# A change to a kernel

A Trainium2 kernel in raw Bass. Each change is traced through the code before it is run; then its result is given, and at the end why.

## The inputs

The reference program's inputs, by name, type and shape:

~~~text
x: float32 [8, 512, 2048]
itok_B_3_7: int32 [8]
L0_cond_weight: float32 [8, 2048, 2048]
L0_ffn_W_res: float32 [16, 2048]
L0_ffn_W_pre: float32 [4, 2048]
L0_ffn_W_post: float32 [4, 2048]
L0_ffn_H_res_base: float32 [4, 4]
L0_ffn_H_pre_base: float32 [4]
L0_ffn_H_post_base: float32 [4]
L0_ffn_gate: float32 [1]
L0_ffn_W_branch: float32 [512, 512]
~~~

## The kernel

This version passes the check below. Parts that the changes do not touch are left out, as marked.

~~~python
from contextlib import ExitStack
import numpy as np
import concourse.bass as bass
from concourse import mybir
F32 = mybir.dt.float32
F32R = mybir.dt.float32r
I32 = mybir.dt.int32
ACT = mybir.ActivationFunctionType
ALU = mybir.AluOpType
AX = mybir.AxisListType.X
P = 128
BATCHES, TOKENS, DIM = 8, 512, 2048
ADAPTERS = 8
STREAMS = 4
C = DIM // STREAMS
TILES = TOKENS // P
CHUNKS = DIM // P
UNIT_CHUNKS = 2
PASS_UNITS = CHUNKS // UNIT_CHUNKS
UNITS = STREAMS * PASS_UNITS
LO_SLOTS = 4
HI_SLOTS = 4
AHEAD = 2
NRES = STREAMS * STREAMS
NLOGIT = NRES + 2 * STREAMS
GATE = NLOGIT
MIX_PAIRS = TILES * 2
OUT_SLOTS = 4
RMS_EPS = 1.1920929e-07
TAU = 0.1
BLOCKS = 2
FAST = 24
FIRST_X = 3
CONSTANTS_AT = 6
WARM_UP = 40
TURN_AT = {True: (0, 1, 2, 3), False: (1, 5, 8, 11)}
PROJECT_AT = {True: (1, 2, 3, 4), False: (4, 8, 11, 15)}
SPLIT_AT = {True: (0, 0, 1, 1), False: (1, 3, 4, 6)}
GATHER_AT = 5
RMS_AT = 0
STATS_AT = 3
BLOCK_AT = (3, 12)
PAIRS = FAST * 6
PAIRS_AT = {4: 20, 5: 20, 6: 20, 7: 20, 8: 10, 9: 17, 10: 20, 11: 17,
            13: 10, 14: 19, 15: 23, 16: 20, 17: 8, 18: 23, 19: 19, 20: 22}
FINAL_AT = 21
PRE_AT = (8, 13, 17, 24)
PRE_T_AT = (10, 15, 23, 27)
PRE_SPLIT_AT = (11, 16, 24, 28)
Y_AT = (13, 18, 25, 28)
MIX_TERMS = STREAMS + 1
MIX_AT = {21: 3, 22: 4, 23: 4, 24: 2, 25: 4, 26: 3, 27: 3, 28: 3, 29: 3, 30: 3, 31: 3, 33: 1, 34: 4}
MIX_AT_LAST = {21: 3, 22: 4, 23: 4, 24: 3, 25: 4, 26: 4, 27: 4, 28: 4, 29: 4, 30: 4, 31: 2}
RESIDUAL_AT = (14, 15, 16, 17, 24, 25, 27, 29)
assert sum(PAIRS_AT.values()) == BLOCKS * PAIRS
assert sum(MIX_AT.values()) == sum(MIX_AT_LAST.values()) == MIX_PAIRS * MIX_TERMS
def mix_plan(last):
    terms, plan = 0, {}
    for U, count in (MIX_AT_LAST if last else MIX_AT).items():
        plan[U] = [divmod(k, MIX_TERMS) for k in range(terms, terms + count)]
        terms += count
    return plan
def stores_at(last):
    return {q: U for U, steps in mix_plan(last).items() for q, j in steps if j == MIX_TERMS - 1}
ASKS, DONES = 9, 10
END_VECTOR = (((0, 0), (0, 1)), ((1, 0), (1, 1)), ((2, 0), (2, 1)), ((3, 0),))
END_TENSOR = ((0, 2), (1, 2), (2, 2), (3, 1), (3, 2))
END_GPSIMD_TERMS = TILES * STREAMS - 2
ROWMAX, LOG, SUM, COLMAX, A, B, INV = range(7)
def build(nc, xt, xn, wt, ids, wall, base, wb, out):
    ctx = ExitStack()
    with ctx:
        def sb(name, shape, dt=F32):
            return ctx.enter_context(nc.sbuf_tensor(name, shape, dt))
        def ps(name, shape):
            return ctx.enter_context(nc.psum_tensor(name, shape, F32))
        def sem(name):
            return ctx.enter_context(nc.semaphore(name))
        def raw_and_low(name, shape):
            place = nc.sbuf_base
            raw = sb(name + "_raw", shape)
            assert nc.sbuf_base - place == int(np.prod(shape[1:])) * 4
            return raw, nc.alloc_sbuf_tensor_at(name + "_lo", shape, F32R, offset=place)
# ... lines 84 to 87 left out
        cond = sb("cond", [P, 2, STREAMS, TILES, C])
        piece = sb("piece", [P, OUT_SLOTS, 2, C])
# ... lines 90 to 100 left out
        logit = sb("logit", [P, TILES, NLOGIT])
        kern = sb("kern", [P, TILES * NRES])
# ... lines 103 to 113 left out
        y_ps = [ps(f"y_ps{i}", [P, C]) for i in range(2)]
# ... lines 115 to 126 left out
        acc_free = sem("acc_free")
        turn_done = sem("turn_done")
        cond_hi_ready, cond_lo_ready = sem("cond_hi_ready"), sem("cond_lo_ready")
        project_done = sem("project_done")
        logit_copied, logit_gathered = sem("logit_copied"), sem("logit_gathered")
        stats_read = sem("stats_read")
        act_ask, act_done = sem("act_ask"), sem("act_done")
        gate_exp, gate_ready = sem("gate_exp"), sem("gate_ready")
        pre_ready, pre_turned = sem("pre_ready"), sem("pre_turned")
        pre_hi_ready, pre_lo_ready = sem("pre_hi_ready"), sem("pre_lo_ready")
        y_ready = sem("y_ready")
        pre_weighed, pre_copied = sem("pre_weighed"), sem("pre_copied")
        y_weighed, base_added = sem("y_weighed"), sem("base_added")
        matrix_ready, diagonal_ready = sem("matrix_ready"), sem("diagonal_ready")
        terms_ready, terms_added = sem("terms_ready"), sem("terms_added")
        summed, summed_copied = sem("summed"), sem("summed_copied")
        step = sem("step")
        mixed = sem("mixed")
        residual_in = [sem(f"residual_in{i}") for i in range(OUT_SLOTS)]
        stored = [sem(f"stored{i}") for i in range(OUT_SLOTS)]
        block = ctx.enter_context(nc.Block())
        def wait_unit(eng, b, unit):
            n, u = divmod(unit, PASS_UNITS)
            if isinstance(b, int) and b * UNITS + unit < 0:
                return
            if u < PASS_UNITS - 1:
                eng.wait_ge(unit_done, (b * STREAMS + n) * (PASS_UNITS - 1) + u + 1)
            else:
                eng.wait_ge(acc_done, (b * STREAMS + n + 1) * TILES)
        def turned_jobs(plan, n, at):
            return [k for k, when in enumerate(plan[n == 0]) if when == at]
        def batches(eng, body, ending):
            for b in range(BATCHES):
                body(b, b % 2, b > 0)
            ending()
        @block.sync
        def _(sp):
            def index(value):
                return value if isinstance(value, int) else sp.snap(value)
            def adapter_of(b):
                return sp.value_load(ids[0:1, bass.ds(b, 1)], min_val=0, max_val=ADAPTERS - 1)
            def load_weights(adapter, b, unit):
                slot = unit % LO_SLOTS
                place = index(adapter * UNITS + unit % UNITS)
                wait_unit(sp, b, unit - LO_SLOTS)
                sp.dma_start(w_raw[:, slot, :, :],
                             wt[bass.ds(place, 1), :, :]
                             .rearrange("a p (k c) -> (a p) k c", k=UNIT_CHUNKS)
                             ).then_inc(w_in[slot], 16)
            def load_x(b, u):
                place = index(b * PASS_UNITS + u)
                wait_unit(sp, b - 1, 3 * PASS_UNITS + u)
                sp.dma_start(x_raw[:, 2 * u:2 * u + 2, :],
                             xt[bass.ds(place, 1), :, :]
                             .rearrange("a p (k s) -> (a p) k s", k=UNIT_CHUNKS)
                             ).then_inc(x_in[u], 16)
            def load_last_residual(q):
                wait_unit(sp, BATCHES - 1, 3 * PASS_UNITS + q)
                sp.dma_start(end_out[:, 2 * q:2 * q + 2, :], rows(xn, (BATCHES - 1) * MIX_PAIRS + q)
                             ).then_inc(x_in[q], 16)
            def ending():
                store(BATCHES - 2, MIX_PAIRS - 1)
                load_last_residual(MIX_PAIRS - 1)
                for q in range(MIX_PAIRS):
                    t, p = divmod(q, 2)
                    streams = [(t, 2 * p), (t, 2 * p + 1)]
                    for n, group in enumerate(END_VECTOR):
                        if group[0] in streams:
                            sp.wait_ge(mixed, 1 + (BATCHES - 1) * MIX_PAIRS + n + 1)
                    for n, stream in enumerate(END_TENSOR):
                        if stream in streams:
                            sp.wait_ge(summed_copied, n + 1)
                    if q == MIX_PAIRS - 1:
                        sp.wait_ge(mixed, 1 + (BATCHES - 1) * MIX_PAIRS + len(END_VECTOR) + 1)
                    elif p == 1:
                        sp.wait_ge(terms_added, (t + 1) * STREAMS)
                    sp.dma_start(rows(out, (BATCHES - 1) * MIX_PAIRS + q),
                                 end_out[:, 2 * q:2 * q + 2, :]).then_inc(stored[q % OUT_SLOTS], 16)
            def rows(t, place):
                return t[bass.ds(place, 1), :, :].rearrange("a p (s c) -> (a p) s c", s=2)
            def store(c, q):
                sp.wait_ge(mixed, 1 + c * MIX_PAIRS + q + 1)
                sp.dma_start(rows(out, c * MIX_PAIRS + q), piece[:, q % OUT_SLOTS, :, :]
                             ).then_inc(stored[q % OUT_SLOTS], 16)
            def body(b, parity, end):
                last = isinstance(b, int) and b == BATCHES - 1
                adapter = adapter_of(b)
                if not end:
                    for u in range(PASS_UNITS):
                        load_x(b, u)
                        if u < AHEAD + 2:
                            load_weights(adapter, b, u)
                        if u == 0:
                            sp.dma_start(base_sb[:], base.to_broadcast([P, NLOGIT + 1])
                                         ).then_inc(base_in, 16)
                    sp.dma_start(wall_raw, wall).then_inc(wall_in, 16)
                    sp.dma_start(wb_raw, wb).then_inc(wb_in, 16)
                else:
                    load_x(b, PASS_UNITS - 1)
                for U in range(UNITS):
                    unit = U + AHEAD + 1
                    if unit < UNITS and (end or U > 0):
                        load_weights(adapter, b, unit)
                    if not last:
                        if unit == UNITS - 1:
                            following = adapter_of(b + 1)
                        if unit >= UNITS:
                            load_weights(following, b, unit)
                    for q in range(MIX_PAIRS):
                        slot, use = q % OUT_SLOTS, q // OUT_SLOTS
                        if b > 1 and stores_at(False)[q] + 1 == U + UNITS:
                            store(b - 2, q)
                        if end and stores_at(last)[q] + 1 == U:
                            store(b - 1, q)
                        if end and U == RESIDUAL_AT[q]:
                            place = index((b - 1) * MIX_PAIRS + q)
                            if use > 0:
                                sp.wait_ge(stored[slot], ((b - 1) * 2 + 1) * 16)
                            sp.dma_start(piece[:, slot, :, :], rows(xn, place)
                                         ).then_inc(residual_in[slot], 16)
                    if not last and U > 3 * PASS_UNITS:
                        load_x(b + 1, U - 3 * PASS_UNITS - 1)
                    if last and U > 3 * PASS_UNITS:
                        load_last_residual(U - 3 * PASS_UNITS - 1)
            batches(sp, body, ending)
            for slot in range(OUT_SLOTS):
                sp.wait_ge(stored[slot], BATCHES * 2 * 16)
        @block.gpsimd
        def _(pool):
            nc.gpsimd.memset(ident[:], 0.0).then_inc(ident_zero, 1)
            pool.wait_ge(ident_zero, 1)
            nc.gpsimd.affine_select(out=ident[:], in_=ident[:], compare_op=ALU.not_equal,
                                    fill=1.0, base=0, pattern=[[-1, P]],
                                    channel_multiplier=1).then_inc(ident_ready, 1)
            def ending():
                first_tile = (BATCHES - 1) * TILES
                def pre_low(t):
                    pool.wait_ge(pre_hi_ready, first_tile + t + 1)
                    pool.wait_ge(pre_copied, t + 1)
                    nc.gpsimd.tensor_tensor(xpre_t[:, 1, :], xpre[:],
                                            xpre_t[:, 0, :].bitcast(F32), ALU.subtract
                                            ).then_inc(pre_lo_ready, 1)
                def add_y(t):
                    for i in range(STREAMS):
                        plane = t * STREAMS + i
                        pool.wait_ge(x_in[plane // 2], (BATCHES + 1) * 16)
                        pool.wait_ge(y_weighed, plane + 1)
                        nc.gpsimd.tensor_tensor(end_out[:, plane, :], end_out[:, plane, :],
                                                end_term[:, i, t, :], ALU.add
                                                ).then_inc(base_added, 1)
                def mix_stream(t):
                    plane = (t + 1) * STREAMS - 1
                    pool.wait_ge(base_added, plane + 1)
                    for j in range(min(STREAMS, END_GPSIMD_TERMS - t * STREAMS)):
                        pool.wait_ge(terms_ready, t * STREAMS + j + 1)
                        if j > 0:
                            pool.wait_ge(terms_added, t * STREAMS + j)
                        nc.gpsimd.tensor_tensor(end_out[:, plane, :], end_out[:, plane, :],
                                                end_term[:, j, t, :], ALU.add
                                                ).then_inc(terms_added, 1)
                pre_low(0)
                for t in range(TILES):
                    if t + 1 < TILES:
                        pre_low(t + 1)
                    add_y(t)
                for t in range(TILES):
                    mix_stream(t)
            ending()
        @block.scalar
        def _(act):
            nc.scalar.preload_act_table_set("natural_log_exp_and_others")
            def w_high(b, unit):
                act.wait_ge(w_in[unit % LO_SLOTS],
                            (b * (UNITS // LO_SLOTS) + unit // LO_SLOTS + 1) * 16)
                wait_unit(act, b, unit - HI_SLOTS)
                nc.scalar.activation(w_hi[:, unit % HI_SLOTS, :, :],
                                     w_raw[:, unit % LO_SLOTS, :, :], ACT.Copy
                                     ).then_inc(w_hi_ready, 1)
            def x_high(b, u):
                act.wait_ge(x_in[u], (b + 1) * 16)
                ks = slice(2 * u, 2 * u + 2)
                nc.scalar.activation(x_hi[:, ks, :], x_raw[:, ks, :], ACT.Copy
                                     ).then_inc(x_hi_ready, 1)
            def evacuate(b, parity, n, t):
                done = (b * STREAMS + n) * TILES + t + 1
                act.wait_ge(acc_done, done)
                if n == 0 and t == 0 and not (isinstance(b, int) and b == 0):
                    act.wait_ge(stats_read, b)
                if n == 0 and not (isinstance(b, int) and b < 2):
                    act.wait_ge(mixed, 1 + (b - 1) * MIX_PAIRS)
                nc.scalar.activation(cond[:, parity, n, t, :], acc[t][:], ACT.Copy
                                     ).then_inc(cond_ready, 1)
                act.wait_ge(cond_ready, done)
                nc.scalar.activation(acc[t][:], acc[t][:], ACT.Square,
                                     accum_out=ssq[:, t, n:n + 1]).then_inc(acc_free, 1)
            def tile_of_previous_pass(b, parity, n, t):
                if n > 0:
                    evacuate(b, parity, n - 1, t)
                else:
                    evacuate(b - 1, 1 - parity, STREAMS - 1, t)
            def ending():
                b, c = BATCHES, BATCHES - 1
                first_tile, job = c * TILES, (BATCHES * STREAMS - 1) * TILES
                asks, dones = c * ASKS, c * DONES
                def weigh(o, i, weight, signal):
                    nc.scalar.activation(o, i, ACT.Copy, scale=weight).then_inc(signal, 1)
                def split_pre(t):
                    act.wait_ge(pre_turned, first_tile + t + 1)
                    if t > 0:
                        act.wait_ge(y_ready, first_tile + t)
                    nc.scalar.activation(xpre_t[:, 0, :], y_ps[t % 2][:], ACT.Copy
                                         ).then_inc(pre_hi_ready, 1)
                    if t > 0:
                        act.wait_ge(pre_lo_ready, first_tile + t)
                    nc.scalar.activation(xpre[:], y_ps[t % 2][:], ACT.Copy
                                         ).then_inc(pre_copied, 1)
                def weigh_streams(t):
                    for j in range(STREAMS):
                        weigh(end_term[:, j, t, :], end_c[:, j, t, :],
                              logit[:, t, NRES + j:NRES + j + 1], pre_weighed)
                def weigh_y(t):
                    act.wait_ge(y_ready, first_tile + t + 1)
                    for i in range(STREAMS):
                        weigh(end_term[:, i, t, :], acc[t][:],
                              logit[:, t, NRES + STREAMS + i:NRES + STREAMS + i + 1], y_weighed)
                def mix_weight(t, i, j):
                    return kern[:, t * NRES + i * STREAMS + j:][:, 0:1]
                def diagonal(n, j):
                    t, i = END_TENSOR[n]
                    weigh(end_diagonal[:, n, j * P:(j + 1) * P], ident[:],
                          mix_weight(t, i, j), diagonal_ready)
                def term(t, j):
                    if j == 0:
                        act.wait_ge(base_added, (t + 1) * STREAMS)
                    weigh(end_term[:, j, t, :], end_c[:, j, t, :], mix_weight(t, 3, j),
                          terms_ready)
                def copy_sum(n):
                    t, i = END_TENSOR[n]
                    act.wait_ge(summed, n + 1)
                    nc.scalar.activation(end_out[:, t * STREAMS + i, :], end_bank[n][:], ACT.Copy
                                         ).then_inc(summed_copied, 1)
                act.wait_ge(acc_done, job + TILES)
                nc.scalar.activation(cond[:, 1, STREAMS - 1, TILES - 1, :], acc[TILES - 1][:],
                                     ACT.Copy).then_inc(cond_ready, 1)
                for k in range(C // P):
                    act.wait_ge(turn_done, job + k + 1)
                    if k == 1:
                        act.wait_ge(y_ready, first_tile)
                    else:
                        act.wait_ge(project_done, job + max(0, k - 1))
                    nc.scalar.activation((cond_t, xpre_t)[k % 2][:, 0, :],
                                         (turn_ps, y_ps[0])[k % 2][:], ACT.Copy
# ... lines 379 to 387 left out
                answer_log_step(asks, 0)
                act.wait_ge(mixed, 1 + c * MIX_PAIRS)
                weigh_streams(0)
                for t in range(TILES):
# ... lines 392 to 407 left out
            def split_turned(job):
                act.wait_ge(turn_done, job + 1)
                if not (isinstance(job, int) and job == 0):
                    act.wait_ge(project_done, job)
                nc.scalar.activation(cond_t[:, 0, :], turn_ps[:], ACT.Copy
                                     ).then_inc(cond_hi_ready, 1)
            def answer(asked, o, i, func, scale=1.0):
                act.wait_ge(act_ask, asked)
                nc.scalar.activation(o, i, func, scale=scale).then_inc(act_done, 1)
            def copy_logits(b):
                act.wait_ge(project_done, b * STREAMS * TILES)
                nc.scalar.activation(xpre[0:2 * NLOGIT, :], logit_ps[0:2 * NLOGIT, :],
                                     ACT.Copy).then_inc(logit_copied, 1)
            def answer_rms(asks, dones):
                answer(asks + 1, vec[:, 1, 0:TILES], vec[:, 0, 0:TILES], ACT.Ln)
                act.wait_ge(act_done, dones + 1)
                nc.scalar.activation(vec[:, 2, 0:TILES], vec[:, 1, 0:TILES], ACT.Exp,
                                     scale=-0.5).then_inc(act_done, 1)
            def answer_softmaxes(asks):
                heads = logit[:, :, NRES:NLOGIT]
                answer(asks + 2, heads, heads, ACT.Exp)
            def answer_log_step(asks, k):
                ask = asks + (3 if k == 0 else 6)
                if k > 0:
                    answer(ask, vec[:, LOG, :], vec[:, SUM, :], ACT.Ln)
                    ask = ask + 1
                answer(ask, work[:], work[:], ACT.Exp)
                answer(ask + 1, vec[:, LOG, :], vec[:, SUM, :], ACT.Ln)
                answer(ask + 2, work[:], work[:], ACT.Exp)
            def body(b, parity, end):
                last = isinstance(b, int) and b == BATCHES - 1
                if not end:
                    for u in range(FIRST_X):
                        x_high(b, u)
                        if u < AHEAD:
                            w_high(b, u)
                asks, dones = (b - 1) * ASKS, (b - 1) * DONES
                for U in range(UNITS):
                    n, u = divmod(U, PASS_UNITS)
                    if u == 0 and (n > 0 or end):
                        tile_of_previous_pass(b, parity, n, TILES - 1)
                    if U + AHEAD < UNITS:
                        w_high(b, U + AHEAD)
                    elif not last:
                        w_high(b + 1, U + AHEAD - UNITS)
                    for k in turned_jobs(SPLIT_AT, n, u):
                        if n > 0 or end:
                            split_turned((b * STREAMS + n - 1) * TILES + k)
                    if end and U == RMS_AT:
                        answer_rms(asks, dones)
                    if end and U == STATS_AT - 1:
                        copy_logits(b)
                    if end and U < 2:
                        x_high(b, PASS_UNITS - 2 + U)
                    if not last and U >= 3 * PASS_UNITS + 2:
                        x_high(b + 1, U - 3 * PASS_UNITS - 2)
                    if not end and U + AHEAD in range(FIRST_X, PASS_UNITS):
                        x_high(b, U + AHEAD)
                    if not end and U == CONSTANTS_AT:
                        act.wait_ge(wall_in, 16)
                        nc.scalar.activation(wall_sb[:, :, 0:NLOGIT], wall_raw, ACT.Copy
                                             ).then_inc(const_hi, 1)
                        act.wait_ge(wb_in, 16)
                        nc.scalar.activation(wb_sb[:, 0, :, :], wb_raw, ACT.Copy
                                             ).then_inc(const_hi, 1)
                        act.wait_ge(base_in, 16)
                        nc.scalar.activation(gate[:, 0:1], base_sb[:, GATE:GATE + 1], ACT.Exp,
                                             scale=-1.0).then_inc(gate_exp, 1)
                    if end and U == STATS_AT:
                        answer_softmaxes(asks)
                    if end and U in BLOCK_AT:
                        answer_log_step(asks, BLOCK_AT.index(U))
                    for t in range(TILES):
                        if end and U == PRE_SPLIT_AT[t]:
                            act.wait_ge(pre_turned, (b - 1) * TILES + t + 1)
                            if t > 0:
                                act.wait_ge(y_ready, (b - 1) * TILES + t)
                            nc.scalar.activation(xpre_t[:, 0, :], y_ps[t % 2][:], ACT.Copy
                                                 ).then_inc(pre_hi_ready, 1)
                    if u == PASS_UNITS - 1:
                        for t in range(TILES - 1):
                            evacuate(b, parity, n, t)
            batches(act, body, ending)
        @block.vector
        def _(dve):
            term_written, count = [0, 0], [0]
            def w_low(b, unit):
                dve.wait_ge(w_hi_ready, b * UNITS + unit + 1)
                lo, hi = unit % LO_SLOTS, unit % HI_SLOTS
                nc.vector.tensor_tensor(w_lo[:, lo, :, :], w_raw[:, lo, :, :],
                                        w_hi[:, hi, :, :].bitcast(F32), ALU.subtract
                                        ).then_inc(w_lo_ready, 1)
            def x_low(b, u):
                dve.wait_ge(x_hi_ready, b * PASS_UNITS + u + 1)
                ks = slice(2 * u, 2 * u + 2)
                nc.vector.tensor_tensor(x_lo[:, ks, :], x_raw[:, ks, :],
                                        x_hi[:, ks, :].bitcast(F32), ALU.subtract
                                        ).then_inc(x_lo_ready, 1)
            def constants():
                dve.wait_ge(const_hi, 2)
                nc.vector.tensor_tensor(wall_sb[:, :, NLOGIT:2 * NLOGIT], wall_raw,
                                        wall_sb[:, :, 0:NLOGIT].bitcast(F32), ALU.subtract
                                        ).then_inc(const_ready, 1)
                nc.vector.tensor_tensor(wb_sb[:, 1, :, :], wb_raw,
                                        wb_sb[:, 0, :, :].bitcast(F32), ALU.subtract
                                        ).then_inc(const_ready, 1)
                dve.wait_ge(ident_ready, 1)
                nc.vector.tensor_tensor(pair_sum[:], ident[0:2 * NLOGIT, 0:NLOGIT],
                                        ident[0:2 * NLOGIT, NLOGIT:2 * NLOGIT], ALU.add
                                        ).then_inc(const_ready, 1)
                dve.wait_ge(gate_exp, 1)
                nc.vector.tensor_scalar(gate[:, 1:2], gate[:, 0:1], 1.0, None, ALU.add
                                        ).then_inc(gate_ready, 1)
                dve.wait_ge(gate_ready, 1)
                nc.vector.reciprocal(gate[:, 1:2], gate[:, 1:2]).then_inc(gate_ready, 1)
                dve.wait_ge(gate_ready, 2)
                nc.vector.tensor_scalar(gate[:, 2:3], gate[:, 1:2], -1.0, 1.0, ALU.mult,
                                        ALU.add).then_inc(mixed, 1)
                dve.wait_ge(mixed, 1)
            def turned_low(job):
                dve.wait_ge(cond_hi_ready, job + 1)
                nc.vector.tensor_tensor(cond_t[:, 1, :], turn_ps[:],
                                        cond_t[:, 0, :].bitcast(F32), ALU.subtract
                                        ).then_inc(cond_lo_ready, 1)
            def body(b, parity, end, alone=False):
# ... lines 533 to 535 left out
                def mark(ins):
                    ins.then_inc(step, 1)
                    count[0] += 1
                    return count[0]
                def after(number):
                    dve.wait_ge(step, number)
                def link(ins):
                    after(mark(ins))
                asked = [0, 0]
                def ask(ins, dones=1):
                    ins.then_inc(act_ask, 1)
                    asked[1] += dones
                    dve.wait_ge(act_done, c * DONES + asked[1])
                tt, reduce = nc.vector.tensor_tensor, nc.vector.tensor_reduce
                by_row = "p (t i j) -> p t i j"
# ... lines 551 to 558 left out
                def small(k):
                    return vec[:, k, :].rearrange("p (t i) -> p t i", i=STREAMS)
                def over_rows(k):
                    return small(k).unsqueeze(3).to_broadcast([P, TILES, STREAMS, STREAMS])
                def over_columns(k):
                    return small(k).unsqueeze(2).to_broadcast([P, TILES, STREAMS, STREAMS])
                def mean_square():
                    dve.wait_ge(acc_free, b * STREAMS * TILES)
                    link(reduce(vec[:, 0, 0:TILES], ssq[:], AX, ALU.add))
                    nc.vector.tensor_scalar(vec[:, 0, 0:TILES], vec[:, 0, 0:TILES], 1.0 / DIM,
                                            RMS_EPS, ALU.mult, ALU.add).then_inc(act_ask, 1)
                    asked[1] += 2
                def statistics():
                    dve.wait_ge(act_done, c * DONES + asked[1])
                    ms, r0, t = vec[:, 0, 0:TILES], vec[:, 2, 0:TILES], vec[:, 4, 0:TILES]
                    link(tt(t, r0, r0, ALU.mult))
# ... lines 575 to 591 left out
                def softmaxes():
                    dve.wait_ge(act_done, c * DONES + asked[1] - 1)
                    link(reduce(head, heads, AX, ALU.add))
                    link(nc.vector.reciprocal(vec[:, A, 0:2 * TILES], vec[:, A, 0:2 * TILES]))
                    link(tt(heads, heads, head_b, ALU.mult))
                def log_step(k):
# ... lines 598 to 606 left out
                    link(reduce(small(ROWMAX), source, AX, ALU.max))
                    tt(work_r, source, over_rows(ROWMAX), ALU.subtract).then_inc(act_ask, 1)
                    asked[1] += 1
                    if k == 0:
                        softmaxes()
                    dve.wait_ge(act_done, c * DONES + asked[1])
                    ask(reduce(small(SUM), work_r, AX, ALU.add))
                    link(tt(vec[:, ROWMAX, :], vec[:, ROWMAX, :], vec[:, LOG, :], ALU.add))
# ... lines 615 to 640 left out
                def final_matrix():
                    after(chain[1])
                    link(tt(kern_r, work_r, over_rows(A), ALU.mult))
                    link(nc.vector.tensor_scalar(kern[:], kern[:], gate[:, 1:2], None, ALU.mult))
                    diagonal = kern[:].rearrange("p (t f) -> p t f", f=NRES)[
                        :, :, 0:NRES:STREAMS + 1]
                    ins = nc.vector.tensor_scalar(diagonal, diagonal, gate[:, 2:3], None, ALU.add)
                    if not alone:
                        link(ins)
                    else:
                        ins.then_inc(matrix_ready, 1)
                        dve.wait_ge(matrix_ready, 1)
                weighed = [0]
                def pre_term(t, j):
                    if t > 0 and j == 0:
                        dve.wait_ge(pre_turned, c * TILES + t)
                    weight = logit[:, t, NRES + j:NRES + j + 1]
                    source = cond[:, 1 - parity, j, t, :]
                    if j == 0:
                        weighed[0] = mark(nc.vector.tensor_scalar(xpre[:], source, weight, None,
                                                                  ALU.mult))
                        return
                    after(weighed[0])
                    ins = nc.vector.scalar_tensor_tensor(
                        out=xpre[:], in0=source, scalar=weight, in1=xpre[:],
                        op0=ALU.mult, op1=ALU.add)
                    if j < STREAMS - 1:
                        weighed[0] = mark(ins)
                    else:
                        ins.then_inc(pre_ready, 1)
                def pre_low(t):
                    dve.wait_ge(pre_hi_ready, c * TILES + t + 1)
                    nc.vector.tensor_tensor(xpre_t[:, 1, :], y_ps[t % 2][:],
                                            xpre_t[:, 0, :].bitcast(F32), ALU.subtract
                                            ).then_inc(pre_lo_ready, 1)
                def mix_term(c, side, q, j):
                    (t, p), slot = divmod(q, 2), q % OUT_SLOTS
                    if j == 0:
                        dve.wait_ge(residual_in[slot], (c * 2 + q // OUT_SLOTS + 1) * 16)
                    for s in range(2):
                        i = 2 * p + s
                        if j < STREAMS:
                            source = cond[:, side, j, t, :]
                            weight = kern[:, t * NRES + i * STREAMS + j:][:, 0:1]
                        else:
                            source = y_ps[t % 2][:]
                            weight = logit[:, t, NRES + STREAMS + i:][:, 0:1]
                            if s == 0:
                                dve.wait_ge(y_ready, c * TILES + t + 1)
                        if j > 0:
                            after(term_written[s])
                        ins = nc.vector.scalar_tensor_tensor(
                            out=piece[:, slot, s, :], in0=source, scalar=weight,
                            in1=piece[:, slot, s, :], op0=ALU.mult, op1=ALU.add)
                        if j == STREAMS and s == 1:
                            ins.then_inc(mixed, 1)
                        else:
                            term_written[s] = mark(ins)
                def share_ending():
                    for k in range(C // P):
                        job = (BATCHES * STREAMS - 1) * TILES + k
                        parts = (cond_t, xpre_t)[k % 2]
                        dve.wait_ge(cond_hi_ready, job + 1)
                        nc.vector.tensor_tensor(parts[:, 1, :], (turn_ps, y_ps[0])[k % 2][:],
                                                parts[:, 0, :].bitcast(F32), ALU.subtract
                                                ).then_inc(cond_lo_ready, 1)
                        if k == 2:
                            mean_square()
                    statistics()
                    for k in range(BLOCKS):
                        log_step(k)
                        scale_pairs(PAIRS)
                    final_matrix()
                    def add_term(t, i, j):
                        plane = end_out[:, t * STREAMS + i, :]
                        return nc.vector.scalar_tensor_tensor(
                            out=plane, in0=end_c[:, j, t, :],
                            scalar=kern[:, t * NRES + i * STREAMS + j:][:, 0:1],
                            in1=plane, op0=ALU.mult, op1=ALU.add)
                    for group in END_VECTOR:
                        dve.wait_ge(base_added, max(t * STREAMS + i for t, i in group) + 1)
                        written = {}
                        for j in range(STREAMS):
                            for stream in group:
# ... lines 725 to 727 left out
                                if j == STREAMS - 1 and stream == group[-1]:
                                    ins.then_inc(mixed, 1)
                                else:
                                    written[stream] = mark(ins)
                    dve.wait_ge(terms_added, END_GPSIMD_TERMS)
                    for k in range(END_GPSIMD_TERMS, TILES * STREAMS):
                        ins = add_term(TILES - 1, STREAMS - 1, k % STREAMS)
                        if k < TILES * STREAMS - 1:
                            link(ins)
                        else:
                            ins.then_inc(mixed, 1)
                if alone:
                    share_ending()
# ... lines 741 to 746 left out
                for U in range(UNITS):
# ... lines 748 to 770 left out
                        if U == PRE_SPLIT_AT[t]:
                            pre_low(t)
                    if U in BLOCK_AT:
                        log_step(BLOCK_AT.index(U))
                    if U in PRE_AT and U < FINAL_AT:
                        for j in range(STREAMS):
                            scale_pairs(1)
                            pre_term(PRE_AT.index(U), j)
                        scale_pairs(PAIRS_AT[U] - STREAMS)
                    else:
                        scale_pairs(PAIRS_AT.get(U, 0))
                    if U == FINAL_AT:
                        final_matrix()
                    steps = mix_plan(last).get(U, ())
                    for place, (q, j) in enumerate(steps):
                        if U in PRE_AT and place < STREAMS:
                            pre_term(PRE_AT.index(U), place)
                        mix_term(c, 1 - parity, q, j)
                    if U in PRE_AT and U > FINAL_AT:
                        for j in range(len(steps), STREAMS):
                            pre_term(PRE_AT.index(U), j)
                    if b > 1:
                        for q, j in mix_plan(False).get(U + UNITS, ()):
                            mix_term(c - 1, parity, q, j)
            batches(dve, body, lambda: body(BATCHES, 0, True, alone=True))
        @block.tensor
        def _(pe):
            def half_unit(b, U, half):
                n, u = divmod(U, PASS_UNITS)
                if not half:
                    pe.wait_ge(w_lo_ready, b * UNITS + U + 1)
                if n == 0 and not half:
                    pe.wait_ge(x_lo_ready, b * PASS_UNITS + u + 1)
                for t in range(half * TILES // 2, (half + 1) * TILES // 2):
                    if u == 0 and not (n == 0 and isinstance(b, int) and b == 0):
                        pe.wait_ge(acc_free, (b * STREAMS + n - 1) * TILES + t + 1)
                    rows = slice(t * P, (t + 1) * P)
                    for k in range(UNIT_CHUNKS):
# ... lines 809 to 817 left out
                if half and u < PASS_UNITS - 1:
                    mm.then_inc(unit_done, 1)
            def turn(source, plane_job, k):
                if k == 0:
                    pe.wait_ge(cond_ready, plane_job + TILES)
                if not (isinstance(plane_job, int) and plane_job + k == 0):
                    pe.wait_ge(cond_lo_ready, plane_job + k)
                for t in range(TILES):
                    mm = nc.tensor.transpose(turn_ps[:, t * P:(t + 1) * P],
                                             source[:, t, k * P:(k + 1) * P], ident[:])
                mm.then_inc(turn_done, 1)
            def project(n, k, job, parts=cond_t):
                pe.wait_ge(cond_lo_ready, job + 1)
                chunk = n * (C // P) + k
                nc.tensor.matmul(logit_ps[0:2 * NLOGIT, :], wall_sb[:, chunk, :],
                                 parts[:, 0, :], start=(chunk == 0), stop=False,
                                 skip_group_check=True)
                mm = nc.tensor.matmul(logit_ps[0:NLOGIT, :], wall_sb[:, chunk, 0:NLOGIT],
                                      parts[:, 1, :], start=False, stop=(chunk == CHUNKS - 1),
                                      skip_group_check=True)
                mm.then_inc(project_done, 1)
            def gather(b):
                pe.wait_ge(logit_copied, b)
                for t in range(TILES):
                    mm = nc.tensor.matmul(turn_ps[:, t * NLOGIT:(t + 1) * NLOGIT],
                                          xpre[0:2 * NLOGIT, t * P:(t + 1) * P], pair_sum[:],
                                          start=True, stop=True)
                mm.then_inc(logit_gathered, 1)
            def turn_pre(c, t):
                tile = c * TILES + t
                pe.wait_ge(pre_ready, tile + 1)
                pe.wait_ge(mixed, 1 + c * MIX_PAIRS + max(0, t - 1) * 2)
                for k in range(C // P):
                    cols = slice(k * P, (k + 1) * P)
                    mm = nc.tensor.transpose(y_ps[t % 2][:, cols], xpre[:, cols], ident[:])
                mm.then_inc(pre_turned, 1)
            def branch(c, t, bank):
                pe.wait_ge(pre_lo_ready, c * TILES + t + 1)
                for k in range(C // P):
                    cols = slice(k * P, (k + 1) * P)
                    high, low = xpre_t[:, 0, cols], xpre_t[:, 1, cols]
                    for m, (stationary, half) in enumerate(((high, 0), (high, 1), (low, 0))):
                        mm = nc.tensor.matmul(bank[:], stationary, wb_sb[:, half, k, :],
                                              start=(k == 0 and m == 0),
                                              stop=(k == C // P - 1 and m == 2))
                mm.then_inc(y_ready, 1)
            def ending():
                first_tile, job = (BATCHES - 1) * TILES, (BATCHES * STREAMS - 1) * TILES
                def turn_last(k):
                    if k == 0:
                        pe.wait_ge(cond_ready, job + TILES - 1)
                    if k == 1:
                        pe.wait_ge(mixed, 1 + (BATCHES - 1) * MIX_PAIRS)
                    else:
                        pe.wait_ge(cond_lo_ready, job + max(0, k - 1))
                    for t in range(TILES):
                        if k == 0 and t == TILES - 1:
                            pe.wait_ge(cond_ready, job + TILES)
                        mm = nc.tensor.transpose((turn_ps, y_ps[0])[k % 2][:, t * P:(t + 1) * P],
                                                 end_c[:, STREAMS - 1, t, k * P:(k + 1) * P],
                                                 ident[:])
                    mm.then_inc(turn_done, 1)
                def turn_terms(t):
                    pe.wait_ge(pre_weighed, (t + 1) * STREAMS)
                    if t > 1:
                        pe.wait_ge(pre_copied, t - 1)
                    for k in range(C // P):
                        cols = slice(k * P, (k + 1) * P)
                        for j in range(STREAMS):
                            mm = nc.tensor.matmul(y_ps[t % 2][:, cols], end_term[:, j, t, cols],
                                                  ident[:], start=(j == 0),
                                                  stop=(j == STREAMS - 1))
                    mm.then_inc(pre_turned, 1)
                turn_last(0)
                for k in range(C // P):
                    if k + 1 < C // P:
                        turn_last(k + 1)
                    project(STREAMS - 1, k, job + k, (cond_t, xpre_t)[k % 2])
                gather(BATCHES)
                pe.wait_ge(acc_free, BATCHES * STREAMS * TILES)
                turn_terms(0)
                for t in range(TILES):
                    if t + 1 < TILES:
                        turn_terms(t + 1)
                    branch(BATCHES - 1, t, acc[t])
                for n, (t, i) in enumerate(END_TENSOR):
                    pe.wait_ge(base_added, (t + 1) * STREAMS)
                    nc.tensor.matmul(end_bank[n][:], ident[:], end_out[:, t * STREAMS + i, :],
                                     start=True, stop=False)
                for n, (t, i) in enumerate(END_TENSOR):
                    for j in range(STREAMS):
                        pe.wait_ge(diagonal_ready, n * STREAMS + j + 1)
                        mm = nc.tensor.matmul(end_bank[n][:],
                                              end_diagonal[:, n, j * P:(j + 1) * P],
                                              end_c[:, j, t, :], start=False,
                                              stop=(j == STREAMS - 1))
                    mm.then_inc(summed, 1)
            def body(b, parity, end):
                for H in range(2 * UNITS):
                    U, half = divmod(H, 2)
                    n = U // PASS_UNITS
                    half_unit(b, U, half)
                    if n > 0 or end:
                        job = (b * STREAMS + n - 1) * TILES
                        plane, side = (n - 1, parity) if n > 0 else (STREAMS - 1, 1 - parity)
                        at = H % (2 * PASS_UNITS)
                        for k in turned_jobs(PROJECT_AT, n, at):
                            project(plane, k, job + k)
                        for k in turned_jobs(TURN_AT, n, at):
                            if n == 1 and k == 0 and not end:
                                pe.wait_ge(const_ready, 3)
                            if n == 1 and k == 0 and end:
                                pe.wait_ge(stats_read, b)
                            turn(cond[:, side, plane, :, :], job, k)
                    if end and H == GATHER_AT:
                        gather(b)
                    for t in range(TILES):
                        if end and half and U == PRE_T_AT[t]:
                            turn_pre(b - 1, t)
                        if end and half and U == Y_AT[t]:
                            branch(b - 1, t, y_ps[t % 2])
# ... lines 939 to 942 left out
def kernel(x, itok_B_3_7, L0_cond_weight, L0_ffn_W_res, L0_ffn_W_pre, L0_ffn_W_post,
# ... lines 944 to 947 left out
    weight = np.asarray(L0_cond_weight)
# ... lines 949 to 951 left out
    xn = x.reshape(BATCHES, TILES, P, 2, 2 * C).transpose(0, 1, 3, 2, 4)
# ... lines 953 to 966 left out
    args = [nc.dram_tensor(name, a.shape, mybir.dt.from_np(a.dtype), kind="ExternalInput").ap()
            for name, a in arrays.items()]
    out = nc.dram_tensor("out", (BATCHES * MIX_PAIRS, P, 2 * C), F32, kind="ExternalOutput").ap()
# ... lines 970 to 974 left out
~~~

## The check

Each version is built for the chip and then run in the instruction-level simulator with its race detector on. The run must end, and the outputs must be finite and agree with the reference within bounds. A version can fail by a data race, a semaphore race, a deadlock, NaN or inf, wrong values, a read of memory that it has not written, or a refusal by the build. The simulator fills memory that was never written with NaN and refuses most reads of bytes that still belong to an earlier tile. The race detector takes semaphore waits and drains, with what follows from them, as order. Queue order serves between TensorE's matmuls and transposes, except in the row-tile case below; on another engine it does not order a compute instruction's write after an earlier compute instruction's read, whatever the distance. It also counts as data races, when nothing orders them, two engines on one PSUM bank and 32-partition quadrant, reads included; two matmuls from different row tiles of one tiling mode into one bank and quadrant; and two Pool instructions in which different Q7 cores both read or both write the same 16 partitions, the cores being counted from each operand's start partition. A wait on an engine's compute instruction covers its earlier compute instructions. Most reads of SBUF or PSUM bytes last written under another tensor's name are refused, padding included.

## Change 1, to the kernel above

~~~diff
--- before.py
+++ after.py
@@ -41,17 +41,17 @@
 STATS_AT = 3
 BLOCK_AT = (3, 12)
 PAIRS = FAST * 6
-PAIRS_AT = {4: 20, 5: 20, 6: 20, 7: 20, 8: 10, 9: 17, 10: 20, 11: 17,
-            13: 10, 14: 19, 15: 23, 16: 20, 17: 8, 18: 23, 19: 19, 20: 22}
+PAIRS_AT = {4: 21, 5: 21, 6: 21, 7: 21, 8: 10, 9: 17, 10: 21, 11: 12,
+            13: 12, 14: 19, 15: 22, 16: 19, 17: 10, 18: 22, 19: 19, 20: 21}
 FINAL_AT = 21
-PRE_AT = (8, 13, 17, 24)
-PRE_T_AT = (10, 15, 23, 27)
-PRE_SPLIT_AT = (11, 16, 24, 28)
-Y_AT = (13, 18, 25, 28)
-MIX_TERMS = STREAMS + 1
-MIX_AT = {21: 3, 22: 4, 23: 4, 24: 2, 25: 4, 26: 3, 27: 3, 28: 3, 29: 3, 30: 3, 31: 3, 33: 1, 34: 4}
-MIX_AT_LAST = {21: 3, 22: 4, 23: 4, 24: 3, 25: 4, 26: 4, 27: 4, 28: 4, 29: 4, 30: 4, 31: 2}
-RESIDUAL_AT = (14, 15, 16, 17, 24, 25, 27, 29)
+PRE_AT = (8, 13, 17, 21)
+PRE_T_AT = (10, 15, 19, 23)
+PRE_SPLIT_AT = (11, 16, 20, 24)
+Y_AT = (13, 18, 22, 25)
+SPREAD_AT = (14, 14, 19, 19, 25, 27, 28, 29)
+MIX_TERMS = STREAMS
+MIX_AT = {21: 1, 22: 3, 23: 3, 24: 3, 25: 3, 26: 3, 27: 2, 28: 2, 29: 3, 30: 2, 31: 3, 33: 1, 34: 3}
+MIX_AT_LAST = {21: 1, 22: 3, 23: 3, 24: 3, 25: 3, 26: 3, 27: 3, 28: 3, 29: 3, 30: 4, 31: 3}
 assert sum(PAIRS_AT.values()) == BLOCKS * PAIRS
 assert sum(MIX_AT.values()) == sum(MIX_AT_LAST.values()) == MIX_PAIRS * MIX_TERMS
 def mix_plan(last):
@@ -142,6 +142,7 @@
         summed, summed_copied = sem("summed"), sem("summed_copied")
         step = sem("step")
         mixed = sem("mixed")
+        y_spread = sem("y_spread")
         residual_in = [sem(f"residual_in{i}") for i in range(OUT_SLOTS)]
         stored = [sem(f"stored{i}") for i in range(OUT_SLOTS)]
         block = ctx.enter_context(nc.Block())
@@ -233,17 +234,10 @@
                         if unit >= UNITS:
                             load_weights(following, b, unit)
                     for q in range(MIX_PAIRS):
-                        slot, use = q % OUT_SLOTS, q // OUT_SLOTS
                         if b > 1 and stores_at(False)[q] + 1 == U + UNITS:
                             store(b - 2, q)
                         if end and stores_at(last)[q] + 1 == U:
                             store(b - 1, q)
-                        if end and U == RESIDUAL_AT[q]:
-                            place = index((b - 1) * MIX_PAIRS + q)
-                            if use > 0:
-                                sp.wait_ge(stored[slot], ((b - 1) * 2 + 1) * 16)
-                            sp.dma_start(piece[:, slot, :, :], rows(xn, place)
-                                         ).then_inc(residual_in[slot], 16)
                     if not last and U > 3 * PASS_UNITS:
                         load_x(b + 1, U - 3 * PASS_UNITS - 1)
                     if last and U > 3 * PASS_UNITS:
@@ -258,6 +252,15 @@
             nc.gpsimd.affine_select(out=ident[:], in_=ident[:], compare_op=ALU.not_equal,
                                     fill=1.0, base=0, pattern=[[-1, P]],
                                     channel_multiplier=1).then_inc(ident_ready, 1)
+            def add_residual(c, q):
+                place, slot = c * MIX_PAIRS + q, q % OUT_SLOTS
+                pool.wait_ge(y_spread, (place + 1) * 2)
+                nc.gpsimd.dma_start(piece[:, slot, :, :], xn[bass.ds(place, 1), :, :]
+                                    .rearrange("a p (s c) -> (a p) s c", s=2),
+                                    accum_op=ALU.add).then_inc(residual_in[slot], 16)
+            for c in range(BATCHES - 1):
+                for q in range(MIX_PAIRS):
+                    add_residual(c, q)
             def ending():
                 first_tile = (BATCHES - 1) * TILES
                 def pre_low(t):
@@ -434,6 +437,14 @@
                 answer(ask, work[:], work[:], ACT.Exp)
                 answer(ask + 1, vec[:, LOG, :], vec[:, SUM, :], ACT.Ln)
                 answer(ask + 2, work[:], work[:], ACT.Exp)
+            def spread_y(c, q):
+                slot, (t, p) = q % OUT_SLOTS, divmod(q, 2)
+                act.wait_ge(y_ready, c * TILES + t + 1)
+                act.wait_ge(stored[slot], (c * MIX_PAIRS + q) // OUT_SLOTS * 16)
+                for s in range(2):
+                    nc.scalar.activation(piece[:, slot, s, :], y_ps[t % 2][:], ACT.Copy,
+                                         scale=logit[:, t, NRES + STREAMS + 2 * p + s:][:, 0:1]
+                                         ).then_inc(y_spread, 1)
             def body(b, parity, end):
                 last = isinstance(b, int) and b == BATCHES - 1
                 if not end:
@@ -484,6 +495,9 @@
                                 act.wait_ge(y_ready, (b - 1) * TILES + t)
                             nc.scalar.activation(xpre_t[:, 0, :], y_ps[t % 2][:], ACT.Copy
                                                  ).then_inc(pre_hi_ready, 1)
+                    for q in range(MIX_PAIRS):
+                        if end and U == SPREAD_AT[q]:
+                            spread_y(b - 1, q)
                     if u == PASS_UNITS - 1:
                         for t in range(TILES - 1):
                             evacuate(b, parity, n, t)
@@ -679,20 +693,14 @@
                         dve.wait_ge(residual_in[slot], (c * 2 + q // OUT_SLOTS + 1) * 16)
                     for s in range(2):
                         i = 2 * p + s
-                        if j < STREAMS:
-                            source = cond[:, side, j, t, :]
-                            weight = kern[:, t * NRES + i * STREAMS + j:][:, 0:1]
-                        else:
-                            source = y_ps[t % 2][:]
-                            weight = logit[:, t, NRES + STREAMS + i:][:, 0:1]
-                            if s == 0:
-                                dve.wait_ge(y_ready, c * TILES + t + 1)
+                        source = cond[:, side, j, t, :]
+                        weight = kern[:, t * NRES + i * STREAMS + j:][:, 0:1]
                         if j > 0:
                             after(term_written[s])
                         ins = nc.vector.scalar_tensor_tensor(
                             out=piece[:, slot, s, :], in0=source, scalar=weight,
                             in1=piece[:, slot, s, :], op0=ALU.mult, op1=ALU.add)
-                        if j == STREAMS and s == 1:
+                        if j == STREAMS - 1 and s == 1:
                             ins.then_inc(mixed, 1)
                         else:
                             term_written[s] = mark(ins)
@@ -846,7 +854,7 @@
             def turn_pre(c, t):
                 tile = c * TILES + t
                 pe.wait_ge(pre_ready, tile + 1)
-                pe.wait_ge(mixed, 1 + c * MIX_PAIRS + max(0, t - 1) * 2)
+                pe.wait_ge(y_spread, (c * TILES + max(0, t - 1)) * STREAMS)
                 for k in range(C // P):
                     cols = slice(k * P, (k + 1) * P)
                     mm = nc.tensor.transpose(y_ps[t % 2][:, cols], xpre[:, cols], ident[:])
~~~

### Trace

1. The diff, hunk by hunk.
   - Constants: PAIRS_AT is redistributed. PRE_AT goes from (8, 13, 17, 24) to (8, 13, 17, 21). PRE_T_AT, PRE_SPLIT_AT and Y_AT move earlier. SPREAD_AT is new, RESIDUAL_AT is gone, MIX_TERMS goes from 5 to 4, and both MIX tables change.
   - New semaphore `y_spread`.
   - SP: the residual load into `piece` and its `stored` wait are removed.
   - Pool: `add_residual` is an accumulating DMA into `piece[:, slot]` that raises `residual_in[slot]`, for 7 batches of 8 pairs.
   - ACT: `spread_y` writes `piece` from `y_ps[t % 2]`, scaled by `logit`, with two `y_spread` increments per pair. It is called at SPREAD_AT.
   - DVE: `mix_term` loses its y term; `mixed` is raised at j == 3.
   - PE: `turn_pre` waits on `y_spread` instead of `mixed`.

2. Assertions. PAIRS_AT for units 4 to 11 gives 84 + 10 + 17 + 21 + 12 = 144. Units 13 to 20 give 12 + 19 + 22 + 19 + 10 + 22 + 19 + 21 = 144. The total is 288 = 2 * 144. MIX_AT gives 1 + 15 + 2 + 2 + 3 + 2 + 3 + 1 + 3 = 32. MIX_AT_LAST gives 1 + 15 + 3 + 3 + 3 + 4 + 3 = 32. MIX_PAIRS * MIX_TERMS = 32, so both assertions hold.

3. Is `piece` free when ACT overwrites it? `act.wait_ge(stored[slot], (c * MIX_PAIRS + q) // OUT_SLOTS * 16)` gives 0 for c=0 q=0, 16 for q=4, 32 for c=1 q=0, and 27 * 16 = 432 for c=6 q=7. These are exactly the earlier stores of that slot. Each store follows `mixed` for its pair, so earlier DVE accesses are covered too. Closed.

4. Is the accumulating DMA ordered? It waits `y_spread >= (place + 1) * 2`: 2 for the first pair, 112 for the last. ACT emits pairs in order q = 0..7, so that threshold covers both halves. DVE waits `residual_in[slot]` at (c * 2 + q // 4 + 1) * 16, one increment per use. The next DMA on the slot comes only after the store and the next spread, so no two increments are in flight on one semaphore. The Trainium skill's DMA page allows accumulate only from GpSimd, which is the issuer here, and warns against another access to the same bytes in between. These waits exclude that. Legal and ordered.

5. Is the copy legal on ACT? It reads fp32 PSUM, writes fp32 SBUF, and takes a [P, 1] scale, which ACTIVATE accepts. `logit` was finished before the pre terms that lead to `y_ready`. The next overwrite of `logit` by DVE comes after the mixing of q=7 (starting at unit 33, that is unit 1 of the next body), whose `residual_in` wait follows the last spread. No hazard appears in the printed lines.

6. Does `turn_pre` free the bank correctly? For t=2 (bank 0) the wait is (4c + 1) * 4, all four spreads of tile 0. For t=3 (bank 1) it is (4c + 2) * 4, tiles 0 and 1. For t=0 and t=1 it is 16c, all of the previous batch. The last reader of each bank is covered, and the earlier split readers are covered through `pre_lo_ready` before `branch`. Closed.

7. Does the new schedule wait in a cycle around the slots? With MIX_AT, the last terms k = 4q + 3 fall at units 22, 24, 25, 26, 28, 30, 31, 34. SP stores one unit later. ACT spreads q=4..7 at 25, 27, 28, 29 need the stores of q=0..3, issued at SP units 23, 25, 26, 27. DVE starts q=4..7 at 27, 29, 30, 33. In the last body the starts are 27, 28, 29, 30, still after the spread units. Those chains run forward.

8. Does every tile still get four pre terms? `pre_term` raises `pre_ready` only in its final branch: `if j < STREAMS - 1: weighed[0] = mark(ins)`, `else: ins.then_inc(pre_ready, 1)`. For U = 8, 13, 17 the guard `if U in PRE_AT and U < FINAL_AT` runs j = 0..3, so tiles 0, 1 and 2 give three increments.

9. Tile 3 now sits at U = 21, and FINAL_AT is 21. The guard `U < FINAL_AT` is false, so the `else` runs `scale_pairs(PAIRS_AT.get(21, 0))`, a count of 0. Then `final_matrix()` runs. `steps` is `mix_plan(last).get(21)`, of length 1 in both tables. The loop `if U in PRE_AT and place < STREAMS: pre_term(PRE_AT.index(U), place)` therefore emits only place 0, that is `pre_term(3, 0)`.

10. Could the closing loop supply j = 1, 2, 3? It is `if U in PRE_AT and U > FINAL_AT: for j in range(len(steps), STREAMS)`. With U = 21 the test is 21 > 21, false. In the starting kernel U was 24, so this loop ran: two steps gave j = 0, 1 and the loop gave 2, 3. No hunk alters this guard. Now j = 1..3 of tile 3 are never emitted.

11. Could the left-out lines 748 to 770 emit them? They are unchanged, and the starting schedule already gets exactly four terms per tile from the printed lines. Any extra term there for tile 3 would be an unseen line, on which nothing is rested.

12. Following it: in body b = 1, c = 0, DVE raises `pre_ready` to 3 in all. PE reaches U = 23, second half, and calls `turn_pre(0, 3)` with `pe.wait_ge(pre_ready, tile + 1)`, a wait for 4. The next possible increment is tile 0 of the following batch, at DVE unit 8 of body 2. Can DVE get there without PE? At U = 24 DVE runs `pre_low(3)`, waiting `pre_hi_ready >= 4`. ACT raises that only after `pre_turned >= 4`, which PE raises only after `turn_pre(0, 3)`. PE waits for DVE, DVE for ACT, ACT for PE: nobody moves.

13. Is anything else met before that point? Up to unit 23 of body 1 the spreads of tiles 0 and 1 (q = 0..3) and the first accumulating DMAs run, all ordered by steps 3 to 6, and the first mixing terms and the store of q = 0 follow them. `pre_term(3, 0)` waits `pre_turned >= 3`, raised by PE at unit 19, so it is ordered after the transpose that read `xpre`. No earlier race or wrong read was found.

14. Weighing: the accumulating DMA and bank reuse are ordered, while the missing terms of tile 3 are a consequence of the constants on every schedule. The forecast is a hang in the second batch body, with PE waiting for `pre_ready` to reach 4.

Verdict before the run: it deadlocks (chance of passing: 3 in 100).

### Result

The version deadlocked.

~~~text
DeadlockException: Deadlock detected!
simulate(): machine quiescent with 17 timeline(s) still parked — deadlock:
  core 0 I-18913: parked on SemWait { wait: SyncWait { sync_type: semaphore, id: 138, ant_name: Some("pre_ready"), wait_mode: sem_ge_imm, wait_value: Some(4), wait_reg: None }, receive_overhead_ns: 12 }
  core 0 I-25687: parked on SemWait { wait: SyncWait { sync_type: semaphore, id: 123, ant_name: Some("unit_done"), wait_mode: sem_ge_imm, wait_value: Some(50), wait_reg: None }, receive_overhead_ns: 0 }
  core 0 I-2597: parked on SemWait { wait: SyncWait { sync_type: semaphore, id: 155, ant_name: Some("y_spread"), wait_mode: sem_ge_imm, wait_value: Some(10), wait_reg: None }, receive_overhead_ns: 8 }
  core 0 I-3247: parked on SemWait { wait: SyncWait { sync_type: semaphore, id: 139, ant_name: Some("pre_turned"), wait_mode: sem_ge_imm, wait_value: Some(4), wait_reg: None }, receive_overhead_ns: 4 }
  core 0 I-6720: parked on SemWait { wait: SyncWait { sync_type: semaphore, id: 140, ant_name: Some("pre_hi_ready"), wait_mode: sem_ge_imm, wait_value: Some(4), wait_reg: None }, receive_overhead_ns: 7 }
[cut]
~~~

## Trying a fix

Steps 9 to 12 hold: the `pre_ready` wait for 4 is `turn_pre(0, 3)`, and the waits for `pre_turned` 4 and `pre_hi_ready` 4 close its cycle. Setting `PRE_AT[3]` equal to `FINAL_AT` set it off. The closing loop has to include that unit, where the matrix already precedes it.

~~~diff
--- before.py
+++ after.py
@@ -795,5 +795,5 @@
                             pre_term(PRE_AT.index(U), place)
                         mix_term(c, 1 - parity, q, j)
-                    if U in PRE_AT and U > FINAL_AT:
+                    if U in PRE_AT and U >= FINAL_AT:
                         for j in range(len(steps), STREAMS):
                             pre_term(PRE_AT.index(U), j)
~~~

At unit 21 the one mixing step places `pre_term(3, 0)`, and the closing loop now adds 1, 2 and 3, so `pre_ready` rises once per tile and PE can transpose at unit 23. Units 8, 13 and 17 keep their path. The new risk is what the hang hid: the spreads of pairs 4 to 7, the reuse of `piece`, and the handover to the ending. Their printed waits run forward; left-out lines leave some doubt. Chance of passing: 85 in 100.

The patched version passed the check.

The pass confirms that tile 3 now gets its four terms and that `pre_ready` reaches each count PE waits for; it says nothing of a chip, where the patched version was not run. The patch cures the fault: the missing instructions are now issued, the only waits that come with them are those of the terms on `step`, and the new schedule stays whole. Moving the last entry of `PRE_AT` to 22 would also reach the closing loop, but was not tested.

## Why change 1 failed

The rule is from the code: a wait for a count needs every increment up to that count to come from an instruction that is in the program and can run without that wait having passed. Before the change the last entry of `PRE_AT` was 24, above `FINAL_AT`, so one of the two strict guards held at each unit of `PRE_AT`. A chip would hang too (not run).

The trace in hindsight. The forecast of the trace was right. Steps 9, 10 and 12 decided it.

Step 3 is false: "27 * 16 = 432 for c=6 q=7". The value is (6 * 8 + 7) // 4 = 13, so 208; its conclusion stands. Step 10 is incomplete: "two steps gave j = 0, 1" holds for `MIX_AT`, but `MIX_AT_LAST` had `24: 3` in the last body.

The result confirms the wait chain. The pass of the patched version settles, for the checker, the doubts over `piece`, `y_spread` and `residual_in`. Step 5, on when `logit` is overwritten, and step 11 leaned on left-out lines.

To carry over. When a schedule constant is moved onto a boundary that code compares with strict `<` and `>`, run that unit by hand through every guard and count the increments each later wait needs.
